# A change to a kernel

A Trainium2 kernel in raw Bass. Each change is traced through the code before it is run; then its result is given, and at the end why.

## The inputs

From the reference program:

~~~python
kernel_name = 'mk_decoder_preln_d1_seqx_r2_e878f8'
~~~

The reference program's inputs, by name, type and shape:

~~~text
x: float32 [16, 224, 512]
ctx_768: float32 [16, 750, 384]
mask_BxS2_bf1: bool [16, 750]
L0_attn_W_in: float32 [3072, 512]
L0_attn_b_in: float32 [3072]
L0_attn_W_out: float32 [512, 1024]
L0_attn_b_out: float32 [512]
L0_xattn_Wq: float32 [512, 512]
L0_xattn_Wk: float32 [384, 512]
L0_xattn_Wv: float32 [384, 512]
L0_xattn_Wo: float32 [512, 512]
L0_ffn_router_w: float32 [8, 512]
L0_ffn_wg: float32 [8, 512, 2048]
L0_ffn_wu: float32 [8, 512, 2048]
L0_ffn_wd: float32 [8, 2048, 512]
~~~

## The kernel

This version passes the check below. Parts that the changes do not touch are left out, as marked.

~~~python
import concourse.bass as bass
from concourse import mybir
from contextlib import ExitStack
import numpy as np
F32 = mybir.dt.float32
F32R = mybir.dt.float32r
I32 = mybir.dt.int32
U32 = mybir.dt.uint32
ALU = mybir.AluOpType
ACT = mybir.ActivationFunctionType
AX = mybir.AxisListType
B, T, D = 16, 224, 512
N = B * T
P = 128
HT = T // 2
# ... lines 16 to 32 left out
class Opening:
    def __init__(self, c, nc):
# ... lines 35 to 41 left out
        self.wq = [place(f"wq{i}", i * KQ, [P, KD, D], F32R) for i in range(2)]
# ... lines 43 to 63 left out
        self.ident = c.enter_context(nc.sbuf_tensor("ident", [P, P], F32))
        def sem(name):
            return c.enter_context(nc.semaphore(name))
# ... lines 67 to 71 left out
def self_attention(nc, x, ctx, cmask, w_in, b_in, w_out, b_out, w_q, w_k, w_v, router_w, cst, x1, x1n, obias, op):
    with ExitStack() as outer:
        def sb(stack, name, shape, dt=F32):
            return stack.enter_context(nc.sbuf_tensor(name, shape, dt))
        def sem(name):
            return outer.enter_context(nc.semaphore(name))
# ... lines 78 to 121 left out
        with ExitStack() as c:
# ... lines 123 to 142 left out
            with nc.Block() as block:
                @block.sync
                def _(sp):
# ... lines 146 to 159 left out
                def _(pe):
# ... lines 161 to 178 left out
                def _(act):
# ... lines 180 to 183 left out
                def _(dve):
# ... lines 185 to 206 left out
        with ExitStack() as c:
# ... lines 208 to 222 left out
            psS = [c.enter_context(nc.psum_tensor(f"psS{i}", [P, 512], F32)) for i in range(2)]
# ... lines 224 to 245 left out
            with nc.Block() as block:
                @block.sync
                def _(sp):
# ... lines 249 to 305 left out
                def _(pe):
# ... lines 307 to 331 left out
                    def scores(t, par):
# ... lines 333 to 336 left out
                        for h in range(2):
                            n, q, to = HT * (h + 1), slice(h * HT, h * HT + HT), h * HT
                            for a, b_ in ((hi, hi), (hi, lo), (lo, hi)):
                                for hd in range(2):
                                    rows = slice(hd * SD, hd * SD + SD)
                                    m = pe.matmul(psS[hd][0:HT, to:to + n], a[rows, 0, q], b_[rows, 1, 0:n],
# ... lines 343 to 436 left out
                def _(act):
# ... lines 438 to 494 left out
                    def high_w(i):
                        act.wait_ge(op.w_loaded[i], 16)
                        act.activation((op.wq, op.wk, op.wv)[i][0][:], op.raws[i][:], ACT.Copy).then_inc(op.w_hi, 1)
# ... lines 498 to 503 left out
                def _(pool):
# ... lines 505 to 528 left out
                def _(dve):
# ... lines 530 to 551 left out
                    def mask_max(t, par):
# ... lines 553 to 556 left out
                        for hd in range(2):
                            for h in range(2):
                                n, to = HT * (h + 1), h * HT
                                m = dve.tensor_tensor_reduce(pr[par][:, hd, to:to + n], psS[hd][0:HT, to:to + n], mask[:, h, 0:n],
# ... lines 561 to 603 left out
                    def low_w(i):
                        hi, lo = (op.wq, op.wk, op.wv)[i]
# ... lines 606 to 639 left out
UNITS = ("K10 V04 M1_0 K11 Q2 V05 Q3 M0_0 X0 X1 "
         "K20 V10 M1_1 K21 V11 V12 V13 N0 M0_1 N1 O0 L "
         "K30 M1_2 O1 K31 V14 V15 C00 C10 Q0 C20 M0_2 C01 Q1 C11 "
         "K00 C21 V00 M1_3 K01 V01 V02 V03 M0_3").split()
# ... lines 644 to 647 left out
U_LAST = U_LAST + "M1_4 N0_14 N1_14 L_14 N0_15 N1_15 L_15".split()
# ... lines 649 to 651 left out
        self.bank = at % BANKS
        self.n = at + b * per_batch
        self.before = at // BANKS + b * (per_batch // BANKS)
        self.after = self.before + 1
# ... lines 656 to 680 left out
def cross_attention(nc, x1, x1n, ctx, cmask, w_o, router_w, cst, x2, rows_w, logits, op):
    with ExitStack() as outer:
        def sb(stack, name, shape, dt=F32):
            return stack.enter_context(nc.sbuf_tensor(name, shape, dt))
        def sem(name):
            return outer.enter_context(nc.semaphore(name))
        wq, wk, wv, wo, ident, rw = op.wq, op.wk, op.wv, op.wo, op.ident, op.rw
        rwT = sb(outer, "rwT", [P, KD, E])
        with ExitStack() as c:
# ... lines 690 to 708 left out
            psS = c.enter_context(nc.psum_tensor("x_psS", [P, 2, 512], F32))
# ... lines 710 to 745 left out
            with nc.Block() as block:
                @block.sync
                def _(sp):
# ... lines 749 to 839 left out
                def _(pool):
# ... lines 841 to 885 left out
                def _(pe):
                    def bank(u):
                        if not (isinstance(u.before, int) and u.before == 0):
                            pe.wait_ge(pj_free[u.bank], u.before)
                        return pj[u.bank]
# ... lines 891 to 904 left out
                    def project_q(u, i, *x_units):
# ... lines 906 to 908 left out
                        for k in range(KD):
                            m = mm3(pe, o[:, 0:T], (wq[0][:, k, cols], wq[1][:, k, cols]), (xT[0][:, k, :], xT[1][:, k, :]),
# ... lines 911 to 927 left out
                        pe.wait_ge(y_ready, 4 * b + 4)
                        o = bank(u)
                        for k in range(KD):
                            m = pe.matmul(o[0:HT, :], yT[:, k, h * HT:(h + 1) * HT], wo[:, k, :], start=(k == 0), stop=(k == KD - 1))
                        m.then_inc(pj_full, 1)
                    def turn_rows(u, b, h, wait=True):
                        if wait:
                            pe.wait_ge(xr_ready, 2 * b + h + 1)
                        o = bank(u)
                        for k in range(KD):
                            m = pe.transpose(o[:, k * HT:(k + 1) * HT], xr[:, h, k * P:(k + 1) * P], ident[0:HT, 0:HT])
                        m.then_inc(pj_full, 1)
                    def route(u, *n_units):
                        for x in n_units:
                            done(x)
                        o = bank(u)
                        for h in range(2):
                            for k in range(KD):
                                m = pe.matmul(o[0:HT, h * E:(h + 1) * E], xrT[h][:, k, :], rwT[:, k, :], start=(k == 0), stop=(k == KD - 1))
                        m.then_inc(pj_full, 1)
                    def turn_max(u, t, i):
                        pe.wait_ge(s_taken, 8 * t + 4 * i + 4)
                        o = bank(u)
                        for n in range(4):
                            m = pe.transpose(o[:, n * HT:(n + 1) * HT], mx[:, 2 * i + n // 2, n % 2:n % 2 + 1].to_broadcast((HT, P)),
                                             ident[0:HT, 0:HT])
                        m.then_inc(pj_full, 1)
                    def scores(t, g, j, h):
                        n, head = 8 * t + 2 * j + h, 4 * g + j
                        if not below(n, 1):
                            pe.wait_ge(s_taken, n)
                        for s in range(2):
                            m = pe.matmul(psS[0:HT, s, 0:376], q_st[0:97, head, h * HT:(h + 1) * HT],
                                          k_st[4 * (g % 2) + j][0:97, SHALF[s]], start=True, stop=True)
                        m.then_inc(s_full, 1)
                    def shifted(t, g, j, units):
                        for i in units:
                            n = 12 * t + 3 * j + i
                            if not below(n, 2):
                                pe.wait_ge(exp_done, n - 1)
                            for s in range(2):
                                r = 2 * i + s
                                m = pe.matmul(psE[(j + i) % 2][0:KR, s * T:(s + 1) * T],
                                              k_st[4 * (g % 2) + j][0:99, r * KR:(r + 1) * KR],
                                              q_st[0:99, 4 * g + j, :], start=True, stop=True)
                            m.then_inc(st_full, 1)
                    def values(t, g):
                        pe.wait_ge(exp_done, 12 * t + 12)
                        if not below(t, 1):
                            pe.wait_ge(y_ready, t)
                        for r in range(KB):
                            for j in range(4):
                                head = 4 * g + j
                                m = pe.matmul(psY[32 * j:32 * j + 32, 0:T], v[:, r, head * XD:(head + 1) * XD],
                                              pt[j][:, r // 2, (r % 2) * T:(r % 2 + 1) * T], start=(r == 0), stop=(r == KB - 1))
                        m.then_inc(y_full, 1)
                    def totals(t, g):
                        if isinstance(t, int) and t == 4 * B - 1:
                            pe.wait_ge(pt_summed, 4 * t + 3)
                            pe.wait_ge(last_sum, 1)
                        else:
                            pe.wait_ge(pt_summed, 4 * t + 4)
                        for j in range(4):
                            m = pe.matmul(psZ[32 * j:32 * j + 32, 0:T], ones[:], ptsum[4 * (g % 2) + j][:], start=True, stop=True)
                        m.then_inc(z_full, 1)
                    pe.wait_ge(op.rw_loaded, 16)
                    for k in range(KD):
                        m = pe.transpose(psYZ[:, k * E:(k + 1) * E], rw[:, k * P:(k + 1) * P], ident[0:E, 0:E])
                    m.then_inc(rw_turned, 1)
                    for h in range(2):
                        turn_x(unit_of(-1, f"X{h}"), 0, h)
                    for s in range(2):
                        for k in range(CD):
                            turn_ctx(unit_of(-1, f"C{k}{s}"), 0, k, s)
                    project_q(unit_of(-1, "Q0"), 0, unit_of(-1, "X0"), unit_of(-1, "X1"))
                    project_q(unit_of(-1, "Q1"), 1)
                    project_k(unit_of(-1, "K00"), 0, 0, unit_of(-1, "C00"), unit_of(-1, "C10"))
                    project_k(unit_of(-1, "K01"), 0, 1, unit_of(-1, "C11"))
                    for r in range(4):
                        project_v(unit_of(-1, f"V0{r}"), 0, r)
# ... lines 1008 to 1013 stand in the diff
                        def U(name):
# ... lines 1015 to 1020 stand in the diff
                                if g == 0:
                                    project_v(U("V05"), 0, 5)
                                elif g == 1:
                                    project_v(U("V12"), 1, 2)
                                elif g == 2 and not last:
                                    turn_ctx(U("C00"), b + 1, 0, 0)
                                    turn_ctx(U("C10"), b + 1, 1, 0)
                                elif g == 3 and not last:
                                    project_v(U("V02"), 0, 2)
                            elif j == 3:
                                turn_max(U(f"M0_{g}"), n, 0)
                                if g == 0 and not last:
                                    turn_x(U("X0"), b + 1, 0)
                                elif g == 1 and old:
                                    turn_rows(U("N1"), b - 2, 1)
                                elif g == 2 and not last:
# ... lines 1037 to 1042 stand in the diff
                                elif g == 1:
                                    project_v(U("V10"), 1, 0)
                                elif g == 3 and not last:
                                    turn_ctx(U("C21"), b + 1, 2, 1)
                                    project_v(U("V00"), 0, 0)
                                if prev:
                                    turn_max(U(f"M1_{g}"), n - 1, 1)
                                if g == 2 and not first:
                                    project_out(U("O1"), b - 1, 1)
                            elif j == 1:
                                if pprev:
                                    totals(n - 2, g)
                                if g == 0:
                                    project_q(U("Q2"), 2)
                                elif g == 1:
                                    project_v(U("V11"), 1, 1)
                                elif g == 2:
                                    project_v(U("V14"), 1, 4)
                                    project_v(U("V15"), 1, 5)
                                elif not last:
                                    project_v(U("V01"), 0, 1)
                            elif j == 2:
                                if g == 0:
                                    project_q(U("Q3"), 3)
                                elif g == 1:
                                    project_v(U("V13"), 1, 3)
                                    if old:
                                        turn_rows(U("N0"), b - 2, 0)
                                elif g == 2 and not last:
                                    project_q(U("Q0"), 0, U("X0"))
                                    turn_ctx(U("C20"), b + 1, 2, 0)
                                elif g == 3 and not last:
                                    project_v(U("V03"), 0, 3)
                            else:
                                if g == 0 and not last:
                                    turn_x(U("X1"), b + 1, 1)
                                elif g == 1:
                                    if not first:
                                        project_out(U("O0"), b - 1, 0)
                                    if old:
                                        route(U("L"), U("N0"), U("N1"))
                                elif g == 2 and not last:
                                    project_q(U("Q1"), 1)
                                    turn_ctx(U("C11"), b + 1, 1, 1)
                        for g in range(4):
                            n, prev, gp = t + g, not (first and g == 0), (g + 3) % 4
                            if g % 2 == 0:
                                pe.wait_ge(q_placed[g // 2], 192 * b + 192)
                            for j in range(4):
                                pe.wait_ge(k_placed[j], placed(b, g))
                                scores(n, g, j, 0)
                                if prev:
                                    if j == 0:
                                        done(U(f"M0_{gp}") if g else unit_of(b - 1, "M0_3"))
                                    elif j == 2:
                                        done(U(f"M1_{g}"))
                                    shifted(n - 1, gp, j, (0, 1))
                                first_gap(g, j)
                                if prev:
                                    shifted(n - 1, gp, j, (2,))
                                scores(n, g, j, 1)
                                second_gap(g, j)
                            if prev:
                                if g == 1:
                                    done(U("V05"))
                                elif g == 3:
                                    done(U("V15"))
                                values(n - 1, gp)
                    all_batches(pe, body)
                    def last_project(h, k):
                        m = pe.matmul(psS[0:HT, h, :], yT[:, k, h * HT:(h + 1) * HT], wo[:, k, :], start=(k == 0), stop=(k == KD - 1))
# ... lines 1114 to 1119 stand in the diff
                    totals(n - 2, 2)
                    turn_rows(last("N0_14"), B - 2, 0)
                    shifted(n - 1, 3, 1, range(3))
                    turn_rows(last("N1_14"), B - 2, 1)
                    done(last("M1_4"))
                    shifted(n - 1, 3, 2, range(3))
                    last_project(0, 0)
                    shifted(n - 1, 3, 3, range(3))
                    for h, k in ((1, 0), (0, 1), (1, 1)):
                        last_project(h, k)
                    values(n - 1, 3)
                    totals(n - 1, 3)
                    for h in range(2):
                        last_project(h, 2)
                    pe.wait_ge(y_ready, n)
                    for h in range(2):
                        last_project(h, 3)
                    route(*(last(f"{x}_14") for x in ("L", "N0", "N1")))
                    turn_rows(last("N0_15"), B - 1, 0)
                    pe.wait_ge(last_norm, 1)
                    turn_rows(last("N1_15"), B - 1, 1, False)
                    route(*(last(f"{x}_15") for x in ("L", "N0", "N1")))
                @block.scalar
                def _(act):
                    def full(u):
                        act.wait_ge(pj_full, u.n + 1)
                        return pj[u.bank]
                    def high_x(u, h):
                        o = full(u)
                        act.activation(xT[0][:, :, h * HT:(h + 1) * HT], o[:, 0:4 * HT].rearrange("p (k t) -> p k t", k=KD),
                                       ACT.Copy).then_inc(hi_done, 1)
                    def high_ctx(u, k, s):
                        o = full(u)
                        act.activation(cT[0][:, k, s * HALF:(s + 1) * HALF], o[:, 0:HALF], ACT.Copy).then_inc(hi_done, 1)
                    def high_q(u, b, i):
                        if i == 0:
                            act.wait_ge(valid_done, b + 1)
                        if i in (0, 2) and not below(b, 1):
                            act.wait_ge(q_placed[i // 2], 192 * b)
                        o = full(u)
                        act.activation(qT[0][:, i, :], o[:, 0:T], ACT.Copy, scale=valid[:, 0:1]).then_inc(hi_done, 1)
                    def high_k(u, b, g, s):
                        if s == 0 and not below(4 * b + g, 2):
                            for j in range(4):
                                act.wait_ge(k_placed[j], placed(b, g - 2) if g > 1 else placed(b - 1, g + 2))
                        o, cols = full(u), KHALF[s]
                        act.activation(kT[g % 2][0][:, cols], o[:, 0:cols.stop - cols.start], ACT.Copy).then_inc(hi_done, 1)
                    def out_v(u, half, r):
                        o = full(u)
                        act.activation(v[:, r, half * 256:half * 256 + 256], o[0:KR, 0:256], ACT.Copy).then_inc(pj_free[u.bank], 1)
                    def high_max(u, g, i):
                        o = full(u)
                        act.activation(q_st[96:99, 4 * g + 2 * i:4 * g + 2 * i + 2, :],
                                       o[96:99, 0:2 * T].rearrange("p (j t) -> p j t", j=2), ACT.Identity,
                                       bias=ident[96:99, 96:97], scale=ident[96:99, 98:99]).then_inc(m_high, 1)
                    def mask(b, i):
                        if i == 0:
                            if not below(b, 1):
                                for j in range(4):
                                    act.wait_ge(k_placed[j], placed(b - 1, 1))
                            act.wait_ge(m_loaded, 16 * b + 16)
                            act.activation(mk[:], mk8[:], ACT.Copy).then_inc(mask_step, 1)
                        elif i == 1:
                            act.wait_ge(valid_done, b + 1)
                            act.wait_ge(mask_step, 3 * b + 1)
                            act.activation(mk[96:97, :], mk[96:97, :], ACT.Copy, scale=BIG, bias=-BIG).then_inc(mask_step, 1)
                        else:
                            act.wait_ge(mask_step, 3 * b + 2)
                            act.activation(mk[96:97, :], mk[96:97, :], ACT.Copy, scale=valid[96:97, :]).then_inc(mask_step, 1)
                    def normalise(b, halves=range(2)):
                        if isinstance(b, int) and b == B - 1:
                            act.wait_ge(rln, RLN_STEPS * B + 20)
                        else:
                            act.wait_ge(newton, NEWTON_STEPS * b + NEWTON_STEPS)
                        if not below(b, 1):
                            act.wait_ge(xr_stored, 16 * b)
                        for h in halves:
                            act.activation(xr[:, h, :], xres[:, h, :], ACT.Identity, bias=lnw[:, 6 + h:7 + h],
                                           scale=lnw[:, 2 + h:3 + h]).then_inc(xr_ready, 1)
                    def out_rows(u, h):
# ... lines 1200 to 1233 left out
                        def U(name):
                            return unit_of(b, name)
# ... lines 1236 to 1320 left out
                    high_max(unit_of(B - 1, "M1_4"), 3, 1)
# ... lines 1322 to 1330 left out
                def _(dve):
# ... lines 1332 to 1358 left out
                    def maximum(t, j, h):
                        dve.wait_ge(s_full, 8 * t + 2 * j + h + 1)
                        dve.tensor_reduce(mx[:, j, h:h + 1], psS[0:HT, :, 0:376], AX.XY, ALU.max).then_inc(s_taken, 1)
# ... lines 1362 to 1413 left out
                        def U(name):
                            return unit_of(b, name)
# ... lines 1416 to 1504 left out
                    low_max(unit_of(B - 1, "M1_4"), 2 * n, 3, 1)
# ... lines 1506 to 1511 left out
                    for h in range(2):
                        dve.wait_ge(last_out, h + 1)
                        dve.tensor_tensor(xres[:, h, :], psS[0:HT, h, :], xres[:, h, :], ALU.add).then_inc(last_added, 1)
# ... lines 1515 to 1557 left out
def experts(nc, out, w_g, w_u, w_d, cst, rows_w, logits):
    with ExitStack() as c:
        def sb(name, shape, dt=F32):
            return c.enter_context(nc.sbuf_tensor(name, shape, dt))
        def sem(name):
            return c.enter_context(nc.semaphore(name))
        def psum(name):
            return c.enter_context(nc.psum_tensor(name, [P, 512], F32))
# ... lines 1566 to 1603 left out
        S = {n: sem("e_" + n) for n in names}
# ... lines 1605 to 1626 left out
        with nc.Block() as block:
            @block.sync
            def _(sp):
# ... lines 1630 to 1673 left out
            def _(pool):
# ... lines 1675 to 1690 left out
                def expert(e, last):
# ... lines 1692 to 1712 left out
                    for t in range(SLOT_TILES):
                        hold(pool, S["gate"], S["y_out"], SLOT_TILES * e + t + 1)
                        rows, _, cols, end = rows_now(t)
# ... lines 1716 to 1724 left out
            def _(pe):
# ... lines 1726 to 1843 left out
            def _(act):
# ... lines 1845 to 1906 left out
            def _(dve):
# ... lines 1908 to 2126 left out
~~~

## The check

Each version is built for the chip and then run in the instruction-level simulator with its race detector on. The run must end, and the outputs must be finite and agree with the reference within bounds. A version can fail by a data race, a semaphore race, a deadlock, NaN or inf, wrong values, a read of memory that it has not written, or a refusal by the build. The simulator fills memory that was never written with NaN and refuses most reads of bytes that still belong to an earlier tile. The race detector takes semaphore waits and drains, with what follows from them, as order. Queue order serves between TensorE's matmuls and transposes, except in the row-tile case below; on another engine it does not order a compute instruction's write after an earlier compute instruction's read, whatever the distance. It also counts as data races, when nothing orders them, two engines on one PSUM bank and 32-partition quadrant, reads included; two matmuls from different row tiles of one tiling mode into one bank and quadrant; and two Pool instructions in which different Q7 cores both read or both write the same 16 partitions, the cores being counted from each operand's start partition. A wait on an engine's compute instruction covers its earlier compute instructions. Most reads of SBUF or PSUM bytes last written under another tensor's name are refused, padding included.

## Change 1, to the kernel above

~~~diff
--- before.py
+++ after.py
@@ -1008,6 +1008,10 @@
                     pe.wait_ge(rw_out, 1)
                     pe.wait_ge(zeroed, 1)
                     pe.wait_ge(wo_loaded, 16)
+                    def throwaway(u, k):
+                        o = bank(u)
+                        for _ in range(k):
+                            pe.matmul(o[:, 0:256], wq[0][:, 0, 0:P], wq[0][:, 1, 0:256], start=True, stop=True)
                     def body(b, first, last):
                         t = 4 * b
                         old = not below(b, 2)
@@ -1015,6 +1019,10 @@
                             return unit_of(b, name)
                         def first_gap(g, j):
                             n, nxt, ng = t + g, not (last and g == 3), (g + 1) % 4
+                            if last and g == 2 and j == 2:
+                                throwaway(U("M0_2"), 3)
+                            elif last and g == 3 and j < 3:
+                                throwaway(U("M0_3" if j else "M1_3"), 7)
                             if j < 2 and nxt:
                                 project_k(U(f"K{ng}{j}"), ng, j, *([U("C21" if j else "C20")] if g == 3 else []))
                             elif j == 2:
@@ -1037,6 +1045,10 @@
                                     turn_ctx(U("C01"), b + 1, 0, 1)
                         def second_gap(g, j):
                             n, prev, pprev = t + g, not (first and g == 0), not (first and g < 2)
+                            if last and g == 2 and j > 1:
+                                throwaway(U("M0_2" if j == 2 else "M1_3"), 6)
+                            elif last and g == 3 and j < 3:
+                                throwaway(U("M0_3" if j else "M1_3"), 5)
                             if j == 0:
                                 if g == 0:
                                     project_v(U("V04"), 0, 4)
@@ -1114,6 +1126,7 @@
                         if k == KD - 1:
                             m.then_inc(last_out, 1)
                     n, last = 4 * B, lambda name: unit_of(B - 1, name)
+                    throwaway(last("M1_4"), 5)
                     done(last("M0_3"))
                     shifted(n - 1, 3, 0, range(3))
                     turn_max(last("M1_4"), n - 1, 1)
~~~

### Trace

1. Hunks in order.
   - Hunk 1 adds `throwaway(u, k)`. It calls `bank(u)`, then issues k matmuls into `o[:, 0:256]` from `wq[0]`, with no increment.
   - Hunk 2, `first_gap`: in the last batch, g=2 j=2 puts 3 into the bank of M0_2, g=3 j=0 puts 7 into that of M1_3, and g=3 j=1,2 put 7 into that of M0_3.
   - Hunk 3, `second_gap`: in the last batch, g=2 j=2 puts 6 into M0_2, g=2 j=3 puts 6 into M1_3, g=3 j=0 puts 5 into M1_3, and g=3 j=1,2 put 5 into M0_3.
   - Hunk 4: after the body, 5 matmuls go into the bank of M1_4, before `done(last("M0_3"))`.

2. Operand shapes. The stationary `wq[0][:, 0, 0:P]` is [128, 128] and the moving `wq[0][:, 1, 0:256]` is [128, 256]. Both are F32R, from `place(f"wq{i}", ..., [P, KD, D], F32R)` with D = 512. `project_q` already feeds `wq[0][:, k, cols]` to the PE. The output is 256 fp32 columns, 1024 of a bank's 2048 bytes. The indices 0 and 1 lie inside KD = 4. Legal.

3. Who writes `wq[0]`? `high_w` does, by `act.activation((op.wq, op.wk, op.wv)[i][0][:], ...)`, in `self_attention`. Cross attention's Q units read it under the same name, up to Q3 at g=0 of the last batch. Could something overwrite it between Q3 and the tail? No printed line writes it, and `cross_attention` takes none of `w_g, w_u, w_d`, so expert weights are not loaded inside this block. The left-out sync and Pool lines cannot be inspected, and nothing printed points to a reuse.

4. Bank rule. `bank(u)` waits `pj_free[u.bank] >= u.before`, with `self.bank = at % BANKS` and `before = at // BANKS + b * (per_batch // BANKS)`. This means that every earlier occupant of the bank has been released. A throwaway for u is safe if it comes after the previous occupant's release and before u's real write. It hangs if that occupant's release depends on PE work issued later. BANKS is not printed. psS takes two banks, psE two and psYZ one, which leaves three of eight, and UNITS has 10+12+14+9 = 45 entries, divisible by 3. Three is taken.

5. Order of the last batch. From the printed `not last` guards, the calls from g=2 on are K30, M1_2, O1, K31, V14, V15, M0_2, M1_3, M0_3, and then M1_4, N0_14, N1_14 and so on. The filtering of U_LAST is partly left out, but it must match these calls. The previous occupants are then M0_2 after K31, M1_3 after V14, M0_3 after V15, and M1_4 after M0_2.

6. M0_2's bank. At g=2 j=2 `first_gap`, K31 (j=1 `first_gap`) has been issued, so the wait can be met. The 3 matmuls land, `second_gap` adds 6, and j=3 `first_gap` runs `turn_max(U("M0_2"), n, 0)`. Does a throwaway for M0_2 follow the real one? The guard in `first_gap` is `j == 2` only, and `second_gap` at j=3 selects M1_3. None follows.

7. M1_3's bank. The first throwaway is at g=2 j=3 `second_gap`. V14 was issued at g=2 j=1. The real `turn_max(U("M1_3"), n - 1, 1)` is at g=3 j=0 `second_gap`, below the added branch in the same call. So the order is 6, 7, 5, then the real write. `done(U("M1_3"))` comes at g=3 j=2, later still.

8. Does the earlier wait for V14 close a cycle? `out_v` on ACT releases it. In an ordinary batch C00 and C10 are turned at g=2 j=2 `first_gap`. With three banks these take the banks of K31 and V14, so the working code already waits for both releases there. Q0 at g=2 j=2 `second_gap` likewise waits for V15. ACT's last-batch branch is left out. If it keeps the common order, V14 and V15 are released without PE work beyond g=2 j=2. At g=2 j=3 `second_gap`, every `shifted` and `scores` of that group is also already queued. No cycle is visible.

9. M0_3's bank. g=3 j=1 and j=2 give 7, 5, 7, 5 matmuls. Its previous occupant V15 was issued at g=2 j=1. The real turn is at g=3 j=3 `first_gap`, where no throwaway runs because of `j < 3`. The last throwaway thus precedes it.

10. M1_4's bank. Its previous occupant M0_2 was covered by `done(U(f"M0_{gp}"))` at g=3 j=0 (gp=2), so the release should already have been waited for. The 5 matmuls precede `turn_max(last("M1_4"), ...)`, which sits after `shifted(n - 1, 3, 0, ...)`. `bank` waits for the same value again there, which is harmless.

11. Races in the bank. The previous readers finish before the `pj_free` increment that the wait names, whichever of ACT and DVE is last; real units rely on the same release. A throwaway adds no increment, so `pj_full` and `u.n + 1` keep their counts, and readers of u wait for the real unit. That increment follows the throwaways on the PE; the Trainium skill states that matmuls start and complete in program order. Two TensorE writes to one bank in queue order are fine unless they come from different row tiles of one tiling mode and go into one quadrant. The throwaway contracts over 128 rows from partition 0, and the max transposes over 112 from partition 0, so no differing row start appears.

12. Values. Could a leftover reach a reader? `turn_max` covers all 128 partitions and columns 0:448, a superset of 0:256. It overwrites, since a transpose carries no accumulation here. The Trainium skill says `first_mm` clears bits over the whole bank. No real accumulation group is open in that bank: each target unit is wholly issued after its throwaways, and groups in psS, psE and psYZ live in other banks.

13. Semaphore races. The repeated waits name the value `before`, and until u is issued the bank can receive no further increment. No other increment can meet them.

14. Weighing. The riskiest new access is the g=2 j=3 `second_gap` write into M1_3's bank, a slot ahead of its real user. `pe.wait_ge(pj_free[u.bank], u.before)` closes it, with V14 already queued. What remains is the left-out ACT order and U_LAST filter. The forecast is that the version passes.

Verdict before the run: it passes the check (chance of passing: 90 in 100).

### Result

The version passed the check. It also gave the right result on a Trainium2 chip.

## Why change 1 passed

A near version failed with a data race:

~~~text
PsumBankConflict: PSUM bank conflict (core 0): DVE READ(x_psS) and the earlier PE WRITE(x_psS) both use PSUM bank 4, partitions 0-31, and nothing orders them: the earlier instruction is PE instruction #16809 and engine DVE is only synchronized with PE instructions through #16799.
Prior Instruction I-9043 :  PE Matmult out=[dt.float32@x_psS_set+896:[[1024, 112], [1, 128]]] in=[dt.float32r@wq0_51_set+512:[[2048, 128], [1, 128]], dt.float32r@wq0_51_set:[[2048, 128], [1, 112]]] start_tensor_calc=True stop_tensor_calc=True tile_size=(128, 128) tile_position=(0, 0) 
[cut]
~~~

From that version to this one (the hunks that bear on the fault; one other is left out):

~~~diff
--- before.py
+++ after.py
@@ -1009,4 +1009,8 @@
                     pe.wait_ge(zeroed, 1)
                     pe.wait_ge(wo_loaded, 16)
+                    def throwaway(u, k):
+                        o = bank(u)
+                        for _ in range(k):
+                            pe.matmul(o[:, 0:256], wq[0][:, 0, 0:P], wq[0][:, 1, 0:256], start=True, stop=True)
                     def body(b, first, last):
                         t = 4 * b
@@ -1014,11 +1018,10 @@
                         def U(name):
                             return unit_of(b, name)
-                        def throwaway(n):
-                            for _ in range(n):
-                                pe.matmul(psS[0:HT, 1, 384:512], wq[0][:, 0, 0:HT], wq[0][:, 1, 0:P], start=True, stop=True)
                         def first_gap(g, j):
                             n, nxt, ng = t + g, not (last and g == 3), (g + 1) % 4
-                            if last and g >= 2 and not (g == 2 and j < 2):
-                                throwaway(6 if j < 3 else 3)
+                            if last and g == 2 and j == 2:
+                                throwaway(U("M0_2"), 3)
+                            elif last and g == 3 and j < 3:
+                                throwaway(U("M0_3" if j else "M1_3"), 7)
                             if j < 2 and nxt:
                                 project_k(U(f"K{ng}{j}"), ng, j, *([U("C21" if j else "C20")] if g == 3 else []))
@@ -1043,6 +1046,8 @@
                         def second_gap(g, j):
                             n, prev, pprev = t + g, not (first and g == 0), not (first and g < 2)
-                            if last and (g == 3 or g == 2 and j > 1):
-                                throwaway(6 if j < 3 else 4)
+                            if last and g == 2 and j > 1:
+                                throwaway(U("M0_2" if j == 2 else "M1_3"), 6)
+                            elif last and g == 3 and j < 3:
+                                throwaway(U("M0_3" if j else "M1_3"), 5)
                             if j == 0:
                                 if g == 0:
~~~

The easiest place to break was a throwaway write into a bank that ScalarE or VectorE was still reading. `bank(u)` prevents this with `pe.wait_ge(pj_free[u.bank], u.before)`. It waits for the previous occupant's release, and the new occupant has no reader until its own unit increments `pj_full`. Every throwaway precedes the real unit: M0_2 gets 3 and 6 before its `turn_max`, M1_3 gets 6, 7 and 5, M0_3 gets 7, 5, 7 and 5, and M1_4 gets 5. The later `turn_max` writes columns 0:448, over the dummy 0:256.

The near version wrote `psS[0:HT, 1, 384:512]` with no wait of its own and no increment. The scores leave those columns unused, but they lie in the same PSUM bank that `maximum` reads as `psS[0:HT, :, 0:376]`. The message names this: output offset 896 = 512 + 384, a DVE READ(x_psS), bank 4, partitions 0-31. VectorE was synchronised only through PE #16799, while the dummy matmul was #16809. The deciding rule is that two engines conflict per bank and 32-partition quadrant, whatever the columns. It comes from the message and from the Trainium skill's page "PSUM — Partial Sum Buffer". The changed lines move the writes into banks guarded by `pj_free`.

The trace in hindsight. The forecast was right. Steps 4 to 10 decided it, with step 11 supplying the missing-reader argument. Recounted: 10 + 12 + 14 + 9 = 45 units, and with three banks the previous occupants are K31, V14, V15 and M0_2. Three banks was inferred, since BANKS is not printed. Steps 5 and 8 rested on the unprinted U_LAST filter and ACT's last-batch order, step 10 on the unprinted body of `done`, and step 3 on unseen sync and Pool lines. The pass settles the doubts about a hang and about an overwrite of `wq[0]` for this version in the simulator; the chip run gave the right result.

To carry over. When filler matmuls are added to a kernel, check that each target bank has been released by its last reader and that no reader touches the bank before the real unit is issued. Unused columns of a bank still being read give no protection.
